# A change to a kernel

A Trainium2 kernel in raw Bass. Each change is traced through the code before it is run; then its result is given, and at the end why.

## The inputs

From the reference program:

~~~python
kernel_name = 'mk_gnn_resnorm_d4_gnn_r8_45e1c8'
~~~

The reference program's inputs, by name, type and shape:

~~~text
x: float32 [6250, 128]
src: int32 [106250]
dst: int32 [106250]
L0_gnn_W: float32 [128, 128]
L0_gnn_att_src: float32 [4, 32]
L0_gnn_att_dst: float32 [4, 32]
L0_gnn_bias: float32 [128]
L1_gnn_W1: float32 [128, 128]
L1_gnn_b1: float32 [128]
L1_gnn_W2: float32 [128, 1]
L1_gnn_b2: float32 [1]
L1_gnn_W4: float32 [128, 128]
L1_gnn_b4: float32 [128]
L2_gnn_Wq: float32 [128, 128]
L2_gnn_Wk: float32 [128, 128]
L2_gnn_Wv: float32 [128, 128]
L2_gnn_W_gcn: float32 [128, 128]
L2_gnn_b_gcn: float32 [128]
L2_gnn_W_lin: float32 [128, 128]
L2_gnn_b_lin: float32 [128]
L3_gnn_eps: float32 []
L3_gnn_W1: float32 [128, 128]
L3_gnn_b1: float32 [128]
L3_gnn_g1: float32 [128]
L3_gnn_be1: float32 [128]
L3_gnn_W2: float32 [128, 128]
L3_gnn_b2: float32 [128]
L3_gnn_g2: float32 [128]
L3_gnn_be2: float32 [128]
~~~

## The kernel

This version passes the check below. Parts that the changes do not touch are left out, as marked.

~~~python
import numpy as np
from contextlib import ExitStack
import concourse.bass as bass
from concourse import mybir
P = 128
N = 6250
E = 106250
D = 128
H = 4
HC = D // H
NB = -(-N // P)
LAST = N - (NB - 1) * P
CB = 7
NCH = NB // CB
# ... lines 15 to 29 left out
WS = D + H + 1
WAB = 2 * D
# ... lines 32 to 40 left out
class Chain:
    def __init__(self, eng, sem):
        self.eng, self.sem, self.n, self.i, self.per = eng, sem, 0, None, 0
# ... lines 44 to 51 left out
    def wait(self):
        self.eng.wait_ge(self.sem, self.n if self.i is None else self.i * self.per + self.n)
    def link(self, ins):
        self.mark(ins)
        self.wait()
def gnn(nc, a, out, table, rel):
    ctx = ExitStack()
    with ctx:
# ... lines 60 to 64 left out
        AB = sb("AB", [P, NB + 1, WAB])
        sums = sb("sums", [P, NB + 1, WS])
# ... lines 67 to 70 left out
        ABf = AB[:, :, :].rearrange("p b c -> p (b c)")
# ... lines 72 to 83 left out
        msg = sb("msg", [P, 2 * BT, WS])
# ... lines 85 to 119 left out
        den = sb("den", [P, CB, H])[:, :, :]
        top = sb("top", [P, 3 * H])
        bound = sb("bound", [P, NB, H])
        own = sb("own", [P, NB, H])
        scal = sb("scal", [P, 12])
        sx = sb("sx", [P, 1])
        bnst = sb("bnst", [P, NFM + 1, 6])
        bnmv = sb("bnmv", [P, 8])
        bank = [ctx.enter_context(nc.psum_tensor(f"bank{i}", [P, 512], F32)) for i in range(8)]
        semaphores = {}
        def sem(phase, name):
            key = f"{phase}_{name}"
            if key not in semaphores:
                semaphores[key] = nc.alloc_semaphore(key)
            return semaphores[key]
        def clear_semaphores():
            nc.clear_and_free_semaphores(list(semaphores.values()))
            semaphores.clear()
            nc.all_engine_barrier()
        def chunk(t, c, of=slice(None)):
            return t[:, bass.ds(c * CB, CB), of]
        def table_rows(l, c):
            return table[l].rearrange("(b p) c -> p b c", p=P)[:, bass.ds(c * CB, CB), :]
        def first_blocks(eng, tile, count):
            return nc.values_load_multi_w_load_instructions(
                blk[0:1, bass.ds(tile, count)], engines=[eng.engine], min_val=0, max_val=NB - 1,
                skip_runtime_bounds_check_because="every dst is below N")[1]
# ... lines 147 to 153 stand in the diff
            seq.wait()
            pass_gate(dve, S)
            for j in range(nb - 1):
                seq.mark(dve.bn_aggr(mv[:, h, j, :], stats[:, h, j, :]))
            seq.wait()
            pass_gate(dve, S)
            dve.bn_aggr(mv[:, h, nb - 1, :], stats[:, h, nb - 1, :]).then_inc(S("var"), 1)
        def root(act, S, m, h, nb):
            act.wait_ge(S("var"), m + 1)
            act.activation(rstd[:, h, 0:nb], mv[:, h, 0:nb, 1], ACT.Sqrt, bias=eps_ln[:, :]).then_inc(S("root"), 1)
        def scale_and_shift(dve, seq, S, m, h, nb, mask):
            r = rstd[:, h, 0:nb]
            dve.wait_ge(S("root"), m + 1)
            seq.link(dve.reciprocal(r, r))
            seq.link(dve.tensor_tensor(r, r, mask, ALU.mult))
            dve.scalar_tensor_tensor(shift[:, h, 0:nb], mv[:, h, 0:nb, 0], -1.0, r, op0=ALU.mult,
                                     op1=ALU.mult).then_inc(S("norm"), 1)
        def apply(act, S, m, h, nb, to, done):
            act.wait_ge(S("norm"), m + 1)
            for j in range(nb):
                act.activation(to(j), tmps[h][:, j:j + 1, :], ACT.Identity, scale=rstd[:, h, j:j + 1],
                               bias=shift[:, h, j:j + 1]).then_inc(S(done), 1)
        def in_turn(eng, step):
            with eng.Fori(0, NCH // 2) as g:
                step(g * 2, 0)
                step(g * 2 + 1, 1)
            step(NCH - 1, 0)
        def in_turn_counted(eng, seq, marks, step):
            with eng.Fori(0, NCH // 2) as g:
                seq.enter(g, 2 * marks)
                step(g * 2, 0)
                step(g * 2 + 1, 1)
                seq.leave(NCH // 2)
            step(NCH - 1, 0)
        def turn_chunk(pe, S, c, h, of, ready, more=0):
            for b, (lo, hi) in enumerate(((0, 4), (4, CB))):
# ... lines 190 to 192 left out
                for j in range(lo, hi):
                    t = pe.transpose(bank[b][:, (j - lo) * P:(j - lo + 1) * P], of[h][:, j, :], ident[:, :])
                t.then_inc(S("turned"), 1)
        def take_chunk(act, S, c, outs):
            act.wait_ge(S("out"), c * outs + 1)
            for b, (lo, hi) in enumerate(((0, 4), (4, CB))):
                act.wait_ge(S("turned"), c * 2 + b + 5)
                act.activation(xTs[:, lo:hi, :], bank[b][:, 0:(hi - lo) * P].rearrange("p (b c) -> p b c", c=P),
                               ACT.Copy).then_inc(S("xT"), 1)
        def prepare():
            def S(name):
                return sem("prep", name)
            dst_t = tmp[:, :, :].bitcast(I32)
            src_t = res[:, :, :].bitcast(I32)
            src_f = AB[:, 0:IC, 0:P]
            to_turn = [relv[:, c, :] for c in range(IC)] + [src_f[:, c, :] for c in range(IC)]
            loads = [(wA[:, 0:D], a["L0_gnn_W"]),
# ... lines 210 to 212 left out
                     (col["b2"][:, :], a["L1_gnn_b2"].partition_broadcast(P)),
                     (row["w2"][:, :], a["L1_gnn_W2"].rearrange("k o -> (k o)").partition_broadcast(P)),
                     (W["q"][:, :], a["L2_gnn_Wq"]), (W["k"][:, :], a["L2_gnn_Wk"]), (W["v"][:, :], a["L2_gnn_Wv"]),
                     (W["gcn"][:, :], a["L2_gnn_W_gcn"]), (W["lin"][:, :], a["L2_gnn_W_lin"]),
                     (W["w1"][:, :], a["L3_gnn_W1"]), (W["w2"][:, :], a["L3_gnn_W2"]),
                     (col["eps"][:, :], a["L3_gnn_eps"].partition_broadcast(P))]
            loads += [(row[r][:, :], a[name].partition_broadcast(P)) for r, name in
                      (("bias", "L0_gnn_bias"), ("b1", "L1_gnn_b1"), ("b4", "L1_gnn_b4"), ("blin", "L2_gnn_b_lin"))]
            loads += [(col[c][:, :], a[name].rearrange("(p o) -> p o", o=1)) for c, name in
                      (("bg", "L2_gnn_b_gcn"), ("lb1", "L3_gnn_b1"), ("g1", "L3_gnn_g1"), ("be1", "L3_gnn_be1"),
                       ("lb2", "L3_gnn_b2"), ("g2", "L3_gnn_g2"), ("be2", "L3_gnn_be2"))]
            with nc.Block() as block:
                @block.sync
                def _(sp):
                    sp.wait_ge(S("filled"), 1)
                    t0 = (IC - 1) * P
                    for v, name in ((dst_t, "dst"), (src_t, "src")):
                        e = a[name]
                        sp.dma_start(v[:, 0:IC - 1, :], e[0:t0 * P].rearrange("(c p e) -> p c e", p=P, e=P)).then_inc(S("idx"), 16)
                        sp.dma_start(v[0:FULL - t0, IC - 1, :], e[t0 * P:FULL * P].rearrange("(p e) -> p e", e=P)).then_inc(S("idx"), 16)
                        sp.dma_start(v[FULL - t0:FULL - t0 + 1, IC - 1, 0:REST],
                                     e[FULL * P:E].rearrange("(p e) -> p e", p=1)).then_inc(S("idx"), 16)
                    sp.dma_start(blk[0:1, BT:BT + FULL], a["dst"][0:FULL * P].rearrange("(t e) -> e t", e=P)[0:1, :],
                                 allow_slow_non_contiguous=True).then_inc(S("first"), 16)
                    sp.dma_start(blk[0:1, BT + FULL:BT + FULL + 1],
# ... lines 238 to 243 stand in the diff
                @block.gpsimd
                def _(pool):
                    seq = Chain(pool, S("pool"))
                    seq.mark(pool.memset(dst_t[:, IC - 1, :], FAR))
                    seq.mark(pool.memset(src_t[:, IC - 1, :], 0))
                    seq.mark(pool.memset(blk[:, :], 0))
                    seq.link(pool.memset(X[:, NB - 1, :], 0.0))
                    pool.sem_inc(S("filled"), 1)
                    seq.mark(pool.memset(ident[:, :], 0.0))
                    seq.mark(pool.memset(hmask[:, :], 1.0))
                    seq.mark(pool.memset(valid[:, :], 1.0))
                    seq.mark(pool.memset(ones[:, :], 1.0))
                    seq.mark(pool.memset(eps_ln[:, :], LN_EPS))
                    seq.mark(pool.iota(node[:, :], pattern=[[P, 2]], base=0, channel_multiplier=1,
                                       allow_small_or_imprecise_dtypes=True))
                    seq.link(pool.iota(iota[:, :], pattern=[[1, 2 * P]], base=0, channel_multiplier=0,
                                       allow_small_or_imprecise_dtypes=True))
                    seq.mark(pool.affine_select(out=ident[:, :], in_=ident[:, :], compare_op=ALU.not_equal, fill=1.0,
                                                base=0, pattern=[[-1, P]], channel_multiplier=1))
                    seq.mark(pool.affine_select(out=valid[:, NB - 1:NB], in_=valid[:, NB - 1:NB], compare_op=ALU.is_ge,
                                                fill=0.0, base=LAST - 1, pattern=[[0, 1]], channel_multiplier=-1))
                    seq.link(pool.affine_select(out=hmask[:, :], in_=hmask[:, :], compare_op=ALU.is_ge, fill=0.0,
                                                base=0, pattern=[[-HC, H]], channel_multiplier=1))
                    seq.link(pool.affine_select(out=hmask[:, :], in_=hmask[:, :], compare_op=ALU.is_ge, fill=0.0,
                                                base=HC - 1, pattern=[[HC, H]], channel_multiplier=-1))
                    pool.sem_inc(S("consts"), 1)
                    seq.mark(pool.memset(sums[:, :, :], 0.0))
                    seq.mark(pool.memset(AB[:, NB, :], 0.0))
                    seq.mark(pool.memset(rows[:, :, 2 * D:2 * D + 1], 1.0))
                    seq.mark(pool.memset(parts[:, NB, :, :], 0.0))
# ... lines 274 to 280 stand in the diff
                    act.wait_ge(S("wt"), 1)
                    act.activation(W["t"][:, :], bank[4][:, 0:P], ACT.Copy).then_inc(S("wt_sb"), 1)
                    act.activation(W["qT"][:, :], bank[4][:, P:2 * P], ACT.Copy).then_inc(S("wt_sb"), 1)
                    act.activation(W["kT"][:, :], bank[4][:, 2 * P:3 * P], ACT.Copy).then_inc(S("wt_sb"), 1)
                    act.activation(W["linT"][:, :], bank[4][:, 3 * P:4 * P], ACT.Copy).then_inc(S("wt_sb"), 1)
                    act.activation(W["w1T"][:, :], bank[5][:, 0:P], ACT.Copy).then_inc(S("wt_sb"), 1)
                    act.activation(W["w2T"][:, :], bank[5][:, P:2 * P], ACT.Copy).then_inc(S("wt_sb"), 1)
                    act.wait_ge(S("wp"), 1)
                    act.activation(wA[:, D:D + 2 * H], bank[6][:, 0:2 * H], ACT.Copy).then_inc(S("act"), 1)
                    act.activation(W["KQ"][:, :], bank[6][:, P:2 * P], ACT.Copy).then_inc(S("act"), 1)
                    act.activation(wG[:, :], bank[6][:, 2 * P:3 * P], ACT.Copy, scale=ALPHA).then_inc(S("act"), 1)
                    act.wait_ge(S("act"), 3)
                @block.tensor
                def _(pe):
                    pe.wait_ge(S("consts"), 1)
                    pe.wait_ge(S("weights"), 1)
                    for b, w in enumerate((wA[:, 0:D], W["q"][:, :], W["k"][:, :], W["lin"][:, :])):
                        pe.transpose(bank[4][:, b * P:(b + 1) * P], w, ident[:, :])
                    pe.transpose(bank[5][:, 0:P], W["w1"][:, :], ident[:, :])
                    pe.transpose(bank[5][:, P:2 * P], W["w2"][:, :], ident[:, :]).then_inc(S("wt"), 1)
                    pe.wait_ge(S("tof"), 1)
                    for j, v in enumerate(to_turn):
                        pe.transpose(bank[j // 4][:, (j % 4) * P:(j % 4 + 1) * P], v, ident[:, :]).then_inc(S("turned"), 1)
                    pe.wait_ge(S("wt_sb"), 6)
                    pe.wait_ge(S("att"), 1)
# ... lines 306 to 310 left out
                def _(dve):
                    seq = Chain(dve, S("dve"))
                    dve.wait_ge(S("idx"), 16 * 6)
                    seq.link(dve.tensor_scalar(firsti[:, :], dst_t[:, :, 0], N - 1, None, op0=ALU.min))
                    seq.link(dve.tensor_scalar(firsti[:, :], firsti[:, :], 7, 7, op0=ALU.logical_shift_right,
                                               op1=ALU.logical_shift_left))
                    seq.link(dve.tensor_copy(firstf[:, :], firsti[:, :]))
                    seq.mark(dve.tensor_copy(src_f, src_t))
                    seq.link(dve.tensor_tensor(relv[:, :, :], dst_t, firstf[:, :].unsqueeze(2).broadcast_to([P, IC, P]),
# ... lines 320 to 326 left out
                    seq.mark(dve.tensor_scalar(att[:, 0:H], hmask[:, :], col["as"][:, :], None, op0=ALU.mult))
                    seq.mark(dve.tensor_scalar(att[:, H:2 * H], hmask[:, :], col["ad"][:, :], None, op0=ALU.mult))
                    seq.link(dve.tensor_scalar(W["gram"][:, :], ones[:, :], col["bg"][:, :], None, op0=ALU.mult))
# ... lines 330 to 335 left out
                    seq.link(dve.scalar_tensor_tensor(row["blin"][:, :], bank[7][:, 0:P], ALPHA, row["blin"][:, :],
                                                      op0=ALU.mult, op1=ALU.add))
        def project():
            def S(name):
                return sem("proj", name)
            with nc.Block() as block:
                @block.tensor
                def _(pe):
                    pe.sem_inc(S("turned"), 1)
                    with pe.Fori(0, NCH) as c:
# ... lines 346 to 360 left out
                def _(act):
                    with act.Fori(0, NCH) as c:
                        act.wait_ge(S("turned"), c * CB + 1)
                        act.activation(res[:, :, :], chunk(X, c), ACT.Copy).then_inc(S("res"), 1)
                        for j in range(CB):
                            act.wait_ge(S("turned"), c * CB + j + 2)
                            act.activation(xT[:, j % 2, :], bank[j % 2][:, 0:P], ACT.Copy).then_inc(S("xT"), 1)
# ... lines 368 to 371 left out
                def _(dve):
                    seq = Chain(dve, S("dve"))
                    dve.sem_inc(S("out_free"), 2)
                    with dve.Fori(0, NCH) as c:
                        for j in range(CB):
                            dve.wait_ge(S("out"), c * CB + j + 1)
                            dve.tensor_copy(AB[:, bass.ds(c * CB + j, 1), 0:D + 2 * H],
                                            bank[2 + j % 2][:, 0:D + 2 * H].unsqueeze(1)).then_inc(S("out_free"), 1)
                    dve.wait_ge(S("out_free"), 2 + NB)
                    a_s, a_d = AB[:, 0:NB, D:D + H], AB[:, 0:NB, D + H:D + 2 * H]
                    dve.tensor_reduce(top[:, 0:H], a_s.rearrange("p b h -> p h b"), axis=AX.X, op=ALU.max).then_inc(S("top"), 1)
                    dve.wait_ge(S("topT"), 1)
                    seq.link(dve.tensor_reduce(top[0:H, H:H + 1], bank[4][0:H, 0:P], axis=AX.X, op=ALU.max))
                    dve.tensor_scalar(top[0:H, 2 * H:3 * H], ident[0:H, 0:H], top[0:H, H:H + 1], None,
                                      op0=ALU.mult).then_inc(S("diag"), 1)
                    seq.link(dve.tensor_tensor(own[:, :, :], a_s, a_d, ALU.add))
                    seq.mark(dve.scalar_tensor_tensor(own[:, :, :], own[:, :, :], SLOPE, own[:, :, :],
                                                      op0=ALU.mult, op1=ALU.max))
                    dve.wait_ge(S("gmax"), 1)
                    seq.link(dve.tensor_tensor(bound[:, :, :], a_d, bank[5][:, 0:H].unsqueeze(1).broadcast_to([P, NB, H]), ALU.add))
                    seq.link(dve.scalar_tensor_tensor(bound[:, :, :], bound[:, :, :], SLOPE, bound[:, :, :],
                                                      op0=ALU.mult, op1=ALU.max))
                    seq.link(dve.scalar_tensor_tensor(AB[:, 0:NB, D + 2 * H:D + 3 * H], bound[:, :, :], -RANGE, own[:, :, :],
                                                      op0=ALU.add, op1=ALU.max))
                    seq.link(dve.tensor_tensor(own[:, :, :], own[:, :, :], AB[:, 0:NB, D + 2 * H:D + 3 * H], ALU.subtract))
                    dve.sem_inc(S("selfz"), 1)
                    rest = AB[:, 0:NB, D + H:D + 3 * H]
                    left = tmp[:, :, :].rearrange("p c d -> p (c d)")[:, 0:NB * 2 * H].rearrange("p (b c) -> p b c", b=NB)
                    for part in range(3):
                        seq.link(dve.tensor_copy(parts[:, 0:NB, part, :], rest))
                        if part < 2:
                            seq.link(dve.tensor_tensor(left, rest, parts[:, 0:NB, part, :], ALU.subtract))
                            rest = left
                @block.sync
                def _(sp):
                    with sp.Fori(0, NCH) as c:
                        sp.wait_ge(S("out_free"), 2 + (c + 1) * CB)
                        sp.dma_start(table_rows(0, c), chunk(AB, c, slice(0, D + H))).then_inc(S("stored"), 16)
                    sp.wait_ge(S("stored"), 16 * NCH)
        def gather_all(pool, l, S, width, taken, before, extra):
# ... lines 412 to 418 left out
            with pool.Fori(1, ITERS) as i:
# ... lines 420 to 430 left out
        def stage_indices(act, S, i, q):
            act.activation(idx[:, q * BT:(q + 1) * BT], srcI[:, bass.ds(i * RT + (q + RB) * BT, BT)],
                           ACT.Copy).then_inc(S("staged"), 1)
# ... lines 434 to 436 left out
        def add_sums(dve, S, tile, k, block, width):
            dve.wait_ge(S("summed"), tile + 1)
            dve.wait_ge(S("added"), tile + 2)
            to = sums[:, bass.ds(block, 2), 0:width]
            dve.tensor_tensor(to, to, bank[4 + k % 2][:, 0:2 * width].rearrange("p (b c) -> p b c", b=2),
                              ALU.add).then_inc(S("added"), 1)
# ... lines 443 to 448 left out
        def load_rel(sp, S):
# ... lines 450 to 453 left out
            with sp.Fori(1, ITERS) as i:
# ... lines 455 to 460 left out
        def mark_edges(dve, S, to, s, q, rounds, b):
# ... lines 462 to 465 left out
            dve.tensor_scalar(to[:, q % 2, b, :], relB[:, q, :], node[:, b:b + 1], None,
# ... lines 467 to 475 left out
        def distance(act, S, t0, k, of, width):
            act.wait_ge(S("hot"), t0 + k + 1)
            act.activation(dist[:, k, 0:width], iota[:, 0:width], ACT.Abs, scale=-1.0,
                           bias=of[:, bass.ds(t0 + k, 1)]).then_inc(S("dist"), 1)
# ... lines 480 to 483 left out
        def sum_zeros(pe, S, width):
            for k in range(BT):
                sum_in_bank(pe, S, k, [ident[:, :]] * 2, iota[:, 0:1].broadcast_to([P, width]), width)
        def add_tile(dve, S, after, k, block, width):
            dve.wait_ge(S("summed"), after + 1)
            dve.wait_ge(S("added"), after + 1)
            to = sums[:, bass.ds(block, 2), 0:width]
            dve.tensor_tensor(to, to, bank[4 + k][:, 0:2 * width].rearrange("p (b c) -> p b c", b=2),
                              ALU.add).then_inc(S("added"), 1)
        def edges0():
            def S(name):
                return sem("e0", name)
            split = parts[:, :, :, :].rearrange("p b s c -> p b (s c)")
            with nc.Block() as block:
# ... lines 498 to 504 left out
                def _(pe):
                    sum_zeros(pe, S, WS)
# ... lines 507 to 509 left out
                    with pe.Fori(0, ITERS) as i:
                        first = first_blocks(pe, i * RT + 3 * BT, RT)
                        for q in range(RB):
# ... lines 513 to 515 left out
                            for k in range(BT):
# ... lines 517 to 519 left out
                                sum_in_bank(pe, S, k, [onehot[:, m + k, b * P:(b + 1) * P] for b in range(2)], msg[:, m + k, :], WS)
                @block.scalar
                def _(act):
# ... lines 523 to 538 left out
                    with act.Fori(0, ITERS) as i:
# ... lines 540 to 543 left out
                def _(dve):
                    dve.sem_inc(S("added"), 1)
                    seq = Chain(dve, S("dve"))
                    def scores(s, q, rounds, step):
                        sc, a_s = score[:, q % 2, :, :], rows[:, q * BT:(q + 1) * BT, D:D + H]
                        of_dst = ofdst[:, :, :]
                        if step == 0:
# ... lines 551 to 553 left out
                            seq.mark(dve.tensor_reduce(of_dst, bank[q % 2][:, 0:BT * 6 * H].rearrange("p (k s c) -> p k c s", k=BT, s=3),
                                                       axis=AX.X, op=ALU.add))
                        if step == 1:
                            seq.wait()
                            dve.wait_ge(S(f"landed{q}"), rounds * 16 * BT)
                            seq.mark(dve.tensor_tensor(sc, a_s, of_dst[:, :, 0:H], ALU.add))
                        if step == 2:
                            seq.wait()
                            seq.mark(dve.scalar_tensor_tensor(sc, sc, SLOPE, sc, op0=ALU.mult, op1=ALU.max))
                        if step == 3:
                            seq.wait()
# ... lines 565 to 570 left out
                    with dve.Fori(0, ITERS) as i:
                        seq.enter(i, 3 * RB)
                        first = first_blocks(dve, i * RT, RT)
                        for q in range(RB):
# ... lines 575 to 577 left out
                            def message(k):
                                if k == 0:
                                    dve.wait_ge(S("weighed"), i * RB + q + 1)
                                w = msg[:, m + k, D:D + H].unsqueeze(2).broadcast_to([P, H, HC])
                                dve.tensor_tensor(msg[:, m + k, 0:D].rearrange("p (h c) -> p h c", h=H),
                                                  rows[:, q * BT + k, 0:D].rearrange("p (h c) -> p h c", h=H), w,
                                                  ALU.mult).then_inc(S("msgs"), 1)
                            scores(*scored, 0)
                            mark_edges(dve, S, onehotTb, *marked, 0)
                            scores(*scored, 1)
                            mark_edges(dve, S, onehotTb, *marked, 1)
                            scores(*scored, 2)
                            for k in range(BT):
                                if k == 1:
                                    scores(*scored, 3)
                                add_tile(dve, S, t0 + k, k, first[q * BT + k], WS)
                                message(k)
                        seq.leave(ITERS)
                    blks = first_blocks(dve, ITERS * RT, BT)
                    for k in range(BT):
                        add_tile(dve, S, ITERS * RT + k, k, blks[k], WS)
        def nodes0():
            def S(name):
                return sem("n0", name)
            PAIRS = -(-CB // 2)
            with nc.Block() as block:
                @block.vector
                def _(dve):
                    seq = Chain(dve, S("dve"))
                    def sums_to_x(c, h):
                        t = tmps[h]
                        acc, w0 = chunk(sums, c, slice(0, D)), chunk(selfw, c)
# ... lines 610 to 637 stand in the diff
                    pe.sem_inc(S("out"), 1)
                    def step(c, h):
                        turn_chunk(pe, S, c, h, ress, "res", 2 * CB)
                        for p in range(PAIRS):
                            pe.wait_ge(S("xT"), c * 2 + p // 2 + 3)
                            pe.wait_ge(S("ab"), c * PAIRS + p + 1)
                            for j in range(2 * p, min(2 * p + 2, CB)):
                                to = bank[2 + p][:, (j % 2) * 2 * D:(j % 2 + 1) * 2 * D]
                                t = pe.matmul(to, xTs[:, j, :], wB[:, :], start=True, stop=True)
                            t.then_inc(S("out"), 1)
                    in_turn(pe, step)
                @block.scalar
                def _(act):
                    act.sem_inc(S("ab"), PAIRS)
                    act.sem_inc(S("xT"), 2)
                    act.sem_inc(S("res"), 2 * CB)
                    def step(c, h):
                        root(act, S, c, h, CB)
                        act.wait_ge(S("turned"), c * 2 + 2)
                        act.wait_ge(S("kept"), c + 1)
# ... lines 658 to 663 stand in the diff
                            act.wait_ge(S("out"), c * PAIRS + p + 2)
                            act.activation(AB[:, bass.ds(c * CB + 2 * p, n), :], bank[2 + p][:, 0:n * 2 * D].rearrange("p (b c) -> p b c", b=n),
                                           ACT.Copy).then_inc(S("ab"), 1)
                    step(0, 0)
                    with act.Fori(0, NCH // 2) as g:
                        for h in (1, 0):
                            step(g * 2 + 2 - h, h)
                            to_AB(g * 2 + 1 - h)
                    to_AB(NCH - 1)
                @block.sync
                def _(sp):
                    with sp.Fori(0, NCH) as c:
                        sp.wait_ge(S("kept"), c + 3)
                        sp.dma_start(table_rows(1, c)[:, :, D:2 * D], chunk(X, c)).then_inc(S("stored"), 16)
                        sp.wait_ge(S("ab"), (c + 2) * PAIRS)
                        sp.dma_start(table_rows(1, c)[:, :, 0:D], chunk(AB, c, slice(0, D))).then_inc(S("stored"), 16)
                    sp.wait_ge(S("stored"), 2 * 16 * NCH)
        def edges1():
            def S(name):
                return sem("e1", name)
            with nc.Block() as block:
                @block.gpsimd
                def _(pool):
                    gather_all(pool, 1, S, 2 * D, S("summed"), BT, True)
                @block.sync
# ... lines 689 to 691 left out
                def _(pe):
# ... lines 693 to 695 left out
                    for q in range(2):
                        spread(pe, S, q, q, blks[q * BT:(q + 1) * BT], onehotT, AB[:, :, 0:D], D)
                    with pe.Fori(0, ITERS) as i:
                        first = first_blocks(pe, i * RT + 3 * BT, RT)
                        for q in range(RB):
                            t0, m = i * RT + q * BT, (q % 2) * BT
                            pe.wait_ge(S("scored"), t0 + BT)
                            spread(pe, S, i * RB + q + 2, q, first[q * BT:(q + 1) * BT], onehotT, AB[:, :, 0:D], D)
# ... lines 704 to 709 left out
                def _(act):
                    def gates_and_onehot(s, q):
                        m = (q % 2) * BT
                        gate = score[:, q % 2, :, 0]
# ... lines 714 to 716 left out
                        act.activation(gate, logit[:, q % 2, :], ACT.Sigmoid, bias=col["b2"][:, :]).then_inc(S("gated"), 1)
                        distance(act, S, s * BT, 2, relF, 2 * P)
                        act.wait_ge(S("gated"), 2 * s + 3)
                        act.activation(minus[:, :], gate, ACT.Copy, scale=-1.0).then_inc(S("gated"), 1)
# ... lines 721 to 724 left out
                        for k in range(BT):
                            act.wait_ge(S("dist"), s * BT + k + 1)
                            act.activation(onehot[:, m + k, :], dist[:, k, :], ACT.Relu, scale=minus[:, k:k + 1],
                                           bias=gate[:, k:k + 1]).then_inc(S("hot"), 1)
# ... lines 729 to 731 left out
                    with act.Fori(0, ITERS) as i:
# ... lines 733 to 736 left out
                def _(dve):
# ... lines 738 to 744 left out
                    def logit_of(s, q, k):
                        if k == 0:
                            seq.wait()
# ... lines 748 to 750 left out
                        dve.scalar_tensor_tensor(d, d, 0.0, row["w2"][:, :], op0=ALU.max, op1=ALU.mult,
                                                 accum_out=logit[:, q % 2, k:k + 1]).then_inc(S("scored"), 1)
                    dve.tensor_tensor(AB[:, 0:NB, 0:D], AB[:, 0:NB, 0:D], row["b1"][:, :].unsqueeze(1).broadcast_to([P, NB, D]),
                                      ALU.add).then_inc(S("b1"), 1)
# ... lines 755 to 760 left out
                    with dve.Fori(0, ITERS) as i:
                        seq.enter(i, RB)
                        first = first_blocks(dve, i * RT, RT)
                        for q in range(RB):
                            t0, s, qn = i * RT + q * BT, i * RB + q + 1, (q + 1) % RB
                            marked = s + 1, (q + 2) % RB, i + (1 if q + 2 < RB else 2)
                            def add(k):
                                add_tile(dve, S, t0 + k, k, first[q * BT + k], D + 1)
                            add(0)
                            mark_edges(dve, S, onehotT, *marked, 0)
                            add(1)
                            mark_edges(dve, S, onehotT, *marked, 1)
                            difference(s, qn, i + (1 if q + 1 < RB else 2))
                            add(2)
                            logit_of(s, qn, 0)
                            logit_of(s, qn, 1)
                            add(3)
# ... lines 778 to 783 left out
        def nodes1():
            def S(name):
                return sem("n1", name)
            with nc.Block() as block:
                @block.vector
                def _(dve):
# ... lines 790 to 792 left out
                    seq.link(dve.reciprocal(dinv[:, :], dinv[:, :]))
                    def sums_to_x(c, h):
                        t = tmps[h]
                        dve.wait_ge(S("res"), (c + 1) * CB)
                        seq.link(dve.scalar_tensor_tensor(t, chunk(sums, c, slice(D, D + 1)).broadcast_to([P, CB, D]), 1.0, chunk(X, c),
                                                          op0=ALU.add, op1=ALU.mult))
                        dve.tensor_tensor(t, t, chunk(sums, c, slice(0, D)), ALU.subtract).then_inc(S("sums_used"), 1)
                        dve.wait_ge(S("sums_used"), c + 1)
                        dve.wait_ge(S("times_degree"), c + 1)
                        seq.link(dve.tensor_tensor(t, t, chunk(AB, c, slice(D, 2 * D)), ALU.add))
                        moments(dve, seq, S, h, CB)
                        scale_and_shift(dve, seq, S, c, h, CB, valid[:, bass.ds(c * CB, CB)])
                    in_turn_counted(dve, seq, 2 + 2 * CB - 1 + 2, sums_to_x)
                @block.gpsimd
                def _(pool):
                    pool.sem_inc(S("kept"), 2)
                    def times_degree(c):
                        r4 = chunk(AB, c, slice(D, 2 * D))
                        pool.tensor_tensor(r4, r4, row["b4"][:, :].unsqueeze(1).broadcast_to([P, CB, D]), ALU.add).then_inc(S("b4"), 1)
                        pool.wait_ge(S("b4"), c + 1)
                        pool.tensor_tensor(r4, r4, degree[:, bass.ds(c * CB, CB)].unsqueeze(2).broadcast_to([P, CB, D]),
                                           ALU.mult).then_inc(S("times_degree"), 1)
                    def keep(c, h):
                        pool.wait_ge(S("res"), (c + 3) * CB)
                        pool.tensor_copy(chunk(X, c), ress[h]).then_inc(S("kept"), 1)
                    times_degree(0)
                    with pool.Fori(0, NCH // 2) as g:
                        for h in range(2):
                            times_degree(g * 2 + h + 1)
                            keep(g * 2 + h, h)
                    keep(NCH - 1, 0)
                    pool.wait_ge(S("kept"), NCH + 2)
                @block.tensor
                def _(pe):
                    zero = iota[:, 0:1].broadcast_to([P, P])
# ... lines 828 to 830 left out
                    def step(c, h):
                        for j in range(CB):
                            pe.wait_ge(S("res"), (c + 2) * CB + j + 1)
                            pe.matmul(bank[6][:, 0:P], ress[h][:, j, :], ress[h][:, j, :], start=False, stop=False, skip_group_check=True)
                            t = pe.matmul(bank[7][:, 0:1], ress[h][:, j, :], ones[:, 0:1], start=False, stop=False, skip_group_check=True)
                        t.then_inc(S("gram_used"), 1)
                    in_turn(pe, step)
# ... lines 838 to 841 left out
                def _(act):
# ... lines 843 to 845 left out
                    def step(c, h):
                        root(act, S, c, h, CB)
                        act.wait_ge(S("gram_used"), c + 1)
                        act.wait_ge(S("kept"), c + 1)
                        pass_gate(act, S)
                        apply(act, S, c, h, CB, lambda j: ress[h][:, j:j + 1, :], "res")
                        act.wait_ge(S("sums_used"), c + 1)
                        act.activation(chunk(sums, c), zeros(CB, WS), ACT.Copy).then_inc(S("cleared"), 1)
                        for j in range(CB):
                            act.wait_ge(S("res"), (c + 2) * CB + j + 1)
                            act.activation(AB[:, bass.ds(c * CB + j, 1), D:2 * D], ress[h][:, j:j + 1, :], ACT.Copy,
                                           scale=dinv[:, bass.ds(c * CB + j, 1)]).then_inc(S("scaled"), 1)
                    in_turn(act, step)
                @block.sync
                def _(sp):
                    with sp.Fori(0, NCH) as c:
                        sp.wait_ge(S("scaled"), (c + 1) * CB)
                        sp.dma_start(table_rows(2, c), chunk(AB, c, slice(D, 2 * D))).then_inc(S("stored"), 16)
                    sp.wait_ge(S("stored"), 16 * NCH)
        def plain_edge_loops(S, l, before, beside):
            def loop(name, eng, body):
# ... lines 867 to 871 left out
                if beside:
                    with eng.Fori(0, NB) as i:
                        body(i, lambda q: beside(name, eng, i, q))
                with eng.Fori(NB if beside else 0, ITERS) as i:
# ... lines 876 to 910 left out
        def edges2():
            def S(name):
                return sem("e2", name)
# ... lines 914 to 929 left out
            def mix_act(act):
                act.activation(W["gram"][:, :], bank[6][:, 0:P], ACT.Copy).then_inc(S("gram_sb"), 1)
                act.activation(sx[:, :], bank[7][:, 0:1], ACT.Copy).then_inc(S("gram_sb"), 1)
                act.wait_ge(S("squares"), 2)
                act.activation(W["gv"][:, :], bank[0][:, 2 * P:3 * P], ACT.Copy).then_inc(S("gv"), 1)
# ... lines 935 to 937 left out
                act.activation(W["gv"][:, :], bank[4][:, 0:P], ACT.Copy).then_inc(S("attnT_sb"), 1)
                act.wait_ge(S("wx"), 1)
                act.activation(wX[:, 0:D], bank[5][:, 0:P], ACT.Copy, scale=BETA * (1 - ALPHA)).then_inc(S("wX"), 1)
            def mix_dve(dve):
                seq = Chain(dve, S("dve"))
                seq.mark(dve.scalar_tensor_tensor(wX[:, D:2 * D], W["linT"][:, :], (1 - BETA) * (1 - ALPHA), ident[:, :],
                                                  op0=ALU.mult, op1=ALU.add))
                dve.wait_ge(S("gw"), 1)
                for b, k in enumerate("qk"):
                    dve.scalar_tensor_tensor(tmp[:, b, :], bank[0][:, b * P:(b + 1) * P], 1.0, W[k][:, :], op0=ALU.mult,
                                             op1=ALU.mult, accum_out=scal[:, b:b + 1]).then_inc(S("squares"), 1)
                dve.wait_ge(S("roots"), 1)
                seq.link(dve.scalar_tensor_tensor(scal[:, 4:5], scal[:, 2:3], float(D), scal[:, 3:4], op0=ALU.mult, op1=ALU.mult))
                seq.link(dve.reciprocal(scal[:, 5:6], scal[:, 4:5]))
                dve.wait_ge(S("u"), 1)
                seq.mark(dve.tensor_scalar(wX[:, 2 * D:2 * D + 1], bank[1][:, 0:1], scal[:, 5:6], None, op0=ALU.mult))
                dve.wait_ge(S("kv"), 1)
                seq.link(dve.scalar_tensor_tensor(W["t"][:, :], bank[3][:, 0:P], scal[:, 5:6], W["v"][:, :],
                                                  op0=ALU.mult, op1=ALU.add))
# ... lines 957 to 961 left out
            def terms_in_x(name, eng, b, q):
                if name == "act":
                    if q == 0:
                        eng.wait_ge(S("turned"), b + 1)
                        eng.activation(res[:, 0:1, :], X[:, bass.ds(b, 1), :], ACT.Copy).then_inc(S("res"), 1)
                    if q == 1:
                        eng.wait_ge(S("turned"), b + 2)
                        eng.activation(xT[:, 0, :], bank[0][:, 0:P], ACT.Copy).then_inc(S("xT"), 1)
                    if q == 2:
                        eng.wait_ge(S("out"), b + 1)
                        eng.activation(AB[:, bass.ds(b, 1), 0:D], bank[1][:, D:2 * D].unsqueeze(1), ACT.Copy).then_inc(S("lin"), 1)
# ... lines 973 to 983 left out
                if name == "dve" and q == 3:
                    eng.wait_ge(S("lin"), b + 1)
                    eng.tensor_scalar(scal[:, 6:7], bank[1][:, 2 * D:2 * D + 1], 1.0, None, op0=ALU.add).then_inc(S("scale"), 1)
# ... lines 987 to 989 left out
                    to = AB[:, bass.ds(b, 1), 0:D]
                    eng.scalar_tensor_tensor(to, bank[1][:, 0:D].unsqueeze(1), scal[:, 7:8], to, op0=ALU.mult,
                                             op1=ALU.add).then_inc(S("combined"), 1)
            plain_edge_loops(S, 2, before, terms_in_x)
        def nodes2():
            def S(name):
                return sem("n2", name)
            HALVES = ((0, 4), (4, CB))
            with nc.Block() as block:
                @block.vector
                def _(dve):
                    seq = Chain(dve, S("dve"))
                    def gcn_input(c, h):
                        dve.wait_ge(S("turned"), c * 2 + 2)
                        dve.tensor_tensor(ress[h], chunk(sums, c, slice(0, D)), chunk(AB, c, slice(D, 2 * D)),
                                          ALU.add).then_inc(S("gcn_in"), 1)
                    def add_gcn(c, h):
                        dve.wait_ge(S("res"), (c + 1) * CB)
                        for b, (lo, hi) in enumerate(HALVES):
# ... lines 1009 to 1011 left out
                            for j in range(lo, hi):
                                seq.mark(dve.scalar_tensor_tensor(
                                    tmps[h][:, j:j + 1, :], bank[2 + 2 * h + b][:, (j - lo) * D:(j - lo + 1) * D].unsqueeze(1),
                                    dinv[:, bass.ds(c * CB + j, 1)], AB[:, bass.ds(c * CB + j, 1), 0:D], op0=ALU.mult, op1=ALU.add))
                        seq.wait()
                        dve.sem_inc(S("out_used"), 1)
                        moments(dve, seq, S, h, CB)
                    def step(c, h, more):
                        add_gcn(c, h)
                        if more:
                            gcn_input(c + 2, h)
                        scale_and_shift(dve, seq, S, c, h, CB, valid[:, bass.ds(c * CB, CB)])
                    gcn_input(0, 0)
                    gcn_input(1, 1)
                    with dve.Fori(0, (NCH - 3) // 2) as g:
# ... lines 1027 to 1034 left out
                def _(pool):
                    with pool.Fori(0, NCH) as c:
                        pool.wait_ge(S("gcn_in"), c + 1)
                        pool.tensor_copy(chunk(sums, c), zeros(CB, WS)).then_inc(S("cleared"), 1)
                    pool.wait_ge(S("cleared"), NCH)
                @block.tensor
                def _(pe):
                    pe.sem_inc(S("turned"), 4)
                    pe.sem_inc(S("out"), 1)
                    def step(c, h):
                        pe.wait_ge(S("gcn_in"), c + 1)
                        pass_gate(pe, S)
                        turn_chunk(pe, S, c, h, ress, None)
                        pe.wait_ge(S("out_used"), c + 1)
                        pass_gate(pe, S)
                        for b, (lo, hi) in enumerate(HALVES):
                            pe.wait_ge(S("xT"), c * 2 + b + 3)
                            for j in range(lo, hi):
                                t = pe.matmul(bank[2 + 2 * h + b][:, (j - lo) * D:(j - lo + 1) * D], xTs[:, j, :], wG[:, :],
                                              start=True, stop=True)
                            t.then_inc(S("out"), 1)
                    in_turn(pe, step)
                @block.scalar
                def _(act):
# ... lines 1059 to 1066 left out
                    with act.Fori(0, (NCH - 3) // 2) as g:
# ... lines 1068 to 1075 left out
                def _(sp):
                    with sp.Fori(0, NCH) as c:
                        sp.wait_ge(S("res"), (c + 3) * CB)
                        sp.dma_start(table_rows(3, c), chunk(X, c)).then_inc(S("stored"), 16)
# ... lines 1080 to 1082 left out
        def nodes3():
            def S(name):
                return sem("n3", name)
            def products(eng, step):
                with eng.Fori(0, NFM // 2) as g:
# ... lines 1088 to 1092 left out
            with nc.Block() as block:
                @block.vector
                def _(dve):
                    seq = Chain(dve, S("dve"))
                    def batch_stats(layer):
                        def step(m, width, b):
                            dve.wait_ge(S("y" + layer), 2 + m + 1)
                            dve.bn_stats(bnst[:, bass.ds(m, 1), :].rearrange("p o c -> p (o c)"),
                                         HT[1][:, bass.ds(m * FM, width)]).then_inc(S("st" + layer), 1)
# ... lines 1102 to 1105 left out
                        seq.link(dve.reciprocal(bnmv[:, 3:4], bnmv[:, 2:3]))
                        seq.link(dve.tensor_tensor(bnmv[:, 4:5], bnmv[:, 3:4], col["g" + layer][:, :], ALU.mult))
                        seq.link(dve.tensor_tensor(bnmv[:, 6:7], bnmv[:, 0:1], bnmv[:, 4:5], ALU.mult))
                        dve.tensor_tensor(bnmv[:, 5:6], col["be" + layer][:, :], bnmv[:, 6:7], ALU.subtract).then_inc(S("bn" + layer), 1)
                    seq.link(dve.tensor_scalar(col["eps"][:, :], col["eps"][:, :], 1.0, None, op0=ALU.add))
                    def own_and_sums(c, h):
                        dve.wait_ge(S("turned"), c * 2 + 2)
                        dve.scalar_tensor_tensor(ress[h], chunk(X, c), col["eps"][:, :], chunk(sums, c, slice(0, D)),
                                                 op0=ALU.mult, op1=ALU.add).then_inc(S("h"), 1)
                    in_turn(dve, own_and_sums)
                    batch_stats("1")
                    batch_stats("2")
                    def to_x(c, h):
                        dve.wait_ge(S("done"), (c + 1) * CB)
                        for b, (lo, hi) in enumerate(HALVES):
# ... lines 1121 to 1123 left out
                            seq.mark(dve.tensor_tensor(tmps[h][:, lo:hi, :], X[:, bass.ds(c * CB + lo, hi - lo), :],
                                                       bank[4 * h + b][:, 0:(hi - lo) * P].rearrange("p (k f) -> p k f", f=P), ALU.add))
                        seq.wait()
# ... lines 1127 to 1129 left out
                    in_turn_counted(dve, seq, 2 + 2 * CB - 1 + 2, to_x)
                @block.tensor
                def _(pe):
# ... lines 1133 to 1137 left out
                    in_turn(pe, turn_input)
                    def product(layer, w):
                        def step(m, width, b):
                            if layer == "2":
                                pe.wait_ge(S("relu1"), m + 1)
                            pe.wait_ge(S("y" + layer), m + 1)
                            pe.matmul(bank[2 + b][:, 0:width], w[:, :], HT[0][:, bass.ds(m * FM, width)],
                                      start=True, stop=True).then_inc(S("p" + layer), 1)
# ... lines 1146 to 1157 left out
                    in_turn(pe, turn_back)
                @block.scalar
                def _(act):
# ... lines 1161 to 1165 left out
                    def take_input(c, h):
                        for b, (lo, hi) in enumerate(HALVES):
                            act.wait_ge(S("turned"), c * 2 + b + 5)
                            act.activation(HT[0][:, bass.ds((c * CB + lo) * P, (hi - lo) * P)], bank[b][:, 0:(hi - lo) * P],
                                           ACT.Copy).then_inc(S("xT"), 1)
                    in_turn(act, take_input)
                    def product(layer):
                        def step(m, width, b):
                            act.wait_ge(S("p" + layer), m + 1)
                            act.activation(HT[1][:, bass.ds(m * FM, width)], bank[2 + b][:, 0:width], ACT.Identity,
                                           bias=col["lb" + layer][:, :]).then_inc(S("y" + layer), 1)
# ... lines 1177 to 1197 left out
                    with act.Fori(0, (NCH - 3) // 2) as g:
# ... lines 1199 to 1206 left out
                def _(sp):
                    whole = out[0:(NB - 1) * P].rearrange("(b p) c -> p b c", p=P)
                    with sp.Fori(0, NCH - 1) as c:
                        sp.wait_ge(S("done"), (c + 3) * CB)
                        sp.dma_start(whole[:, bass.ds(c * CB, CB), :], chunk(X, c)).then_inc(S("wrote"), 16)
# ... lines 1212 to 1245 left out
~~~

## The check

Each version is built for the chip and then run in the instruction-level simulator with its race detector on. The run must end, and the outputs must be finite and agree with the reference within bounds. A version can fail by a data race, a semaphore race, a deadlock, NaN or inf, wrong values, a read of memory that it has not written, or a refusal by the build. The simulator fills memory that was never written with NaN and refuses most reads of bytes that still belong to an earlier tile.

## Change 1, to the kernel above

~~~diff
--- before.py
+++ after.py
@@ -147,7 +147,9 @@
         def zeros(k, width):
             return iota[:, 0:1].unsqueeze(2).broadcast_to([P, k, width])
         def pass_gate(eng, S):
-            eng.sem_inc(S("gate" + str(eng.engine)[-4:]), 1)
+            name = {nc.vector.engine: "dve_gate", nc.gpsimd.engine: "pool_gate", nc.scalar.engine: "act_gate",
+                    nc.tensor.engine: "pe_gate"}[eng.engine]
+            eng.sem_inc(S(name), 1)
         def moments(dve, seq, S, h, nb):
             for j in range(nb):
                 seq.mark(dve.bn_stats(stats[:, h, j, :], tmps[h][:, j, :]))
@@ -238,6 +240,8 @@
                                  a["dst"][FULL * P:FULL * P + 1].rearrange("(p e) -> p e", p=1)).then_inc(S("first"), 16)
                     sp.dma_start(X[:, 0:NB - 1, :], a["x"][0:(NB - 1) * P].rearrange("(b p) c -> p b c", p=P)).then_inc(S("x"), 16)
                     sp.dma_start(X[0:LAST, NB - 1, :], a["x"][(NB - 1) * P:N]).then_inc(S("x"), 16)
+                    for to, of in loads[1::2]:
+                        sp.dma_start(to, of).then_inc(S("w"), 16)
                     sp.wait_ge(S("relb"), 1)
                     sp.dma_start(rel.rearrange("(c p e) -> p c e", p=P, e=P), relb[:, :, :]).then_inc(S("x"), 16)
                     sp.wait_ge(S("x"), 48)
@@ -274,7 +278,7 @@
                     seq.link(pool.memset(msg[:, :, WS - 1:WS], 1.0))
                 @block.scalar
                 def _(act):
-                    for to, of in loads:
+                    for to, of in loads[0::2]:
                         act.dma_start(to, of).then_inc(S("w"), 16)
                     act.wait_ge(S("w"), 16 * len(loads))
                     act.sem_inc(S("weights"), 1)
@@ -610,28 +614,33 @@
                         dve.wait_ge(S("res"), (c + 1) * CB)
                         seq.mark(dve.tensor_tensor(den, chunk(sums, c, slice(D, D + H)), w0, ALU.add))
                         for_heads = t.rearrange("p b (h c) -> p b h c", h=H)
-                        seq.link(dve.tensor_tensor(for_heads, chunk(AB, c, slice(0, D)).rearrange("p b (h c) -> p b h c", h=H),
-                                                   w0.unsqueeze(3).broadcast_to([P, CB, H, HC]), ALU.mult))
+                        dve.wait_ge(S("own_part"), c + 1)
+                        seq.link(dve.tensor_tensor(t, chunk(AB, c, slice(0, D)), acc, ALU.add))
                         seq.mark(dve.reciprocal(den, den))
-                        seq.link(dve.tensor_tensor(t, t, acc, ALU.add))
                         dve.tensor_copy(degree[:, bass.ds(c * CB, CB)].unsqueeze(2), chunk(sums, c, slice(WS - 1, WS))).then_inc(S("sums_used"), 1)
                         seq.link(dve.tensor_tensor(for_heads, for_heads, den.unsqueeze(3).broadcast_to([P, CB, H, HC]), ALU.mult))
                         seq.link(dve.tensor_tensor(t, t, row["bias"][:, :].unsqueeze(1).broadcast_to([P, CB, D]), ALU.add))
                         seq.link(dve.scalar_tensor_tensor(t, t, 0.0, chunk(X, c), op0=ALU.max, op1=ALU.add))
                         moments(dve, seq, S, h, CB)
                         scale_and_shift(dve, seq, S, c, h, CB, valid[:, bass.ds(c * CB, CB)])
-                    in_turn_counted(dve, seq, 7 + 2 * CB - 1 + 2, sums_to_x)
+                    in_turn_counted(dve, seq, 6 + 2 * CB - 1 + 2, sums_to_x)
                 @block.gpsimd
                 def _(pool):
                     pool.sem_inc(S("kept"), 2)
-                    def step(c, h):
-                        pool.wait_ge(S("sums_used"), c + 1)
-                        pool.tensor_copy(chunk(sums, c), zeros(CB, WS)).then_inc(S("cleared"), 1)
+                    def own_part(c):
+                        xw = chunk(AB, c, slice(0, D)).rearrange("p b (h c) -> p b h c", h=H)
+                        pool.tensor_tensor(xw, xw, chunk(selfw, c).unsqueeze(3).broadcast_to([P, CB, H, HC]),
+                                           ALU.mult).then_inc(S("own_part"), 1)
+                    def keep(c, h):
                         pool.wait_ge(S("res"), (c + 3) * CB)
                         pool.tensor_copy(chunk(X, c), ress[h]).then_inc(S("kept"), 1)
-                    in_turn(pool, step)
+                    own_part(0)
+                    with pool.Fori(0, NCH // 2) as g:
+                        for h in range(2):
+                            own_part(g * 2 + h + 1)
+                            keep(g * 2 + h, h)
+                    keep(NCH - 1, 0)
                     pool.wait_ge(S("kept"), NCH + 2)
-                    pool.wait_ge(S("cleared"), NCH)
                 @block.tensor
                 def _(pe):
                     pe.sem_inc(S("turned"), 4)
@@ -658,6 +667,8 @@
                         pass_gate(act, S)
                         apply(act, S, c, h, CB, lambda j: ress[h][:, j:j + 1, :], "res")
                         take_chunk(act, S, c, PAIRS)
+                        act.wait_ge(S("sums_used"), c + 1)
+                        act.activation(chunk(sums, c), zeros(CB, WS), ACT.Copy).then_inc(S("cleared"), 1)
                     def to_AB(c):
                         for p in range(PAIRS):
                             n = min(2, CB - 2 * p)
~~~

### Trace

1. The diff, in order.
   - `pass_gate`: the semaphore name now comes from a dict keyed by `eng.engine` ("dve_gate", "pool_gate", "act_gate", "pe_gate").
   - prepare, sync: issues `loads[1::2]`, +16 each on `w`, after the two `X` loads and before the wait on `relb`.
   - prepare, scalar: issues `loads[0::2]`; its wait stays at `16 * len(loads)`.
   - nodes0, vector: the multiply of `AB` by `w0` goes; a wait on `own_part` comes in; `t = AB + acc` takes that place, ahead of `reciprocal(den, den)`; the `t + acc` link after the reciprocal goes; the mark count changes from 7 to 6 in its first term.
   - nodes0, gpsimd: the clearing of `sums` goes with both its waits; `own_part` scales `AB[:, :, 0:D]` in place by `selfw`; `keep` holds the copy into `X`; the final wait on `cleared` goes.
   - nodes0, scalar: after `take_chunk`, waits on `sums_used` and clears the chunk of `sums`.

2. Gate names. `sem(phase, name)` makes one semaphore per key, and the four values differ. Printed callers pass dve, act and pe, all among the dict's keys. Does any printed semaphore share a name such as "dve_gate"? The chains use "dve" and "pool", which are different keys. No printed wait reads a gate. This closes.

3. Split loads. Indices 0, 2, 4... go to act and 1, 3, 5... to sync, so each destination is written once. Can `act.wait_ge(S("w"), 16 * len(loads))` be met early by the other queue's increments? The threshold is the sum of all increments, so every engine share of every load must have arrived. The Trainium skill's DMA page warns about intermediate counts from DMAs sharing a semaphore; this wait uses no intermediate value. `act.sem_inc(S("weights"), 1)` follows it, and PE waits `weights` before its transposes.
   Can sync stall first? Its only printed wait ahead of these loads is `filled`, which gpsimd increments after four memsets that wait on no load. Its `x` wait of 48 still counts two `X` loads and one `rel` store. Plain loads are legal on both queues. This closes for the printed lines; some DVE waits in prepare are left out.

4. gpsimd order in nodes0. NB = 49 and NCH = 7, so `Fori(0, 3)`. Issued: own_part(0); g=0: own_part(1), keep(0,0), own_part(2), keep(1,1); g=1: own_part(3), keep(2,0), own_part(4), keep(3,1); g=2: own_part(5), keep(4,0), own_part(6), keep(5,1); then keep(6,0). Seven own parts, seven keeps.
   Does keep block a needed own part? keep(0,0) waits `res` >= 21, which is 14 seeded plus the seven of apply(0). Apply(0) needs DVE chunk 0, which needs `own_part` >= 1, already issued. DVE chunk 2 needs `own_part` >= 3, issued after keep(0,0), which does not need chunk 2. ACT at c=2 waits `kept` >= 3, met by keep(0,0) above the seed of 2. At the end keep(6,0) waits `res` >= 63 = 14 + 49. No cycle.

5. The in-place write of `AB`. `xw` is SBUF and `selfw` is broadcast as a second SBUF tensor input; GpSimd touches no PSUM here. Chunk c is scaled once. The DVE reader comes after `dve.wait_ge(S("own_part"), c + 1)`. ACT overwrites the chunk in `to_AB(c)` only after `out`, which follows xT, apply(c), `norm` and so the linked DVE add that read `AB`. Read and later overwrite are ordered.

6. The ACT clear. `sums_used` rises on the degree copy. The other readers of that `sums` chunk are the den addition and `t = AB + acc`. `seq.link(dve.tensor_tensor(t, ...))` waits for both marks before DVE goes on to the copy. So count c+1 covers all three readers. At c=0 the wait is 1, at c=6 it is 7; ACT sees it after apply(c), for which DVE has already passed the copy. No stall. For the removed `cleared` wait, whether the block's end covers the last clear is not visible in printed lines; ACT's later `ab` increments follow the clear on ACT's strict FIFO, and sync waits for `ab`. No fault is claimed here.

7. Mark count. den is mark 1, `t` add 2, reciprocal 3, head multiply 4, bias 5, max-and-add 6. `moments` has seven bn_stats and six marked bn_aggr, 13 = 2*7-1. `scale_and_shift` has two links. Total 21 = 6 + 14 - 1 + 2. The chain's arithmetic agrees.

8. The DVE waits around `den`, now in order:
   - `seq.mark(dve.tensor_tensor(den, ...))`: n = 1.
   - `seq.link(dve.tensor_tensor(t, ...))`: n = 2 and wait for 2. den's sum is visible.
   - `seq.mark(dve.reciprocal(den, den))`: n = 3, no wait, since `link` is `mark` followed by `wait`.
   - `dve.tensor_copy(degree...)`, incrementing `sums_used`; no wait.
   - `seq.link(dve.tensor_tensor(for_heads, for_heads, den..., ALU.mult))`: reads den; its wait for 4 comes after it.
   
   Is anything between the reciprocal and the multiply waiting for count 3? Formerly `seq.link(dve.tensor_tensor(t, t, acc, ALU.add))` stood there; its trailing wait covered the reciprocal's mark as well as its own. That line is removed, and its replacement was put before the reciprocal. `sums_used` is an increment, not a wait, and DVE does not wait on it before the multiply. The hole occurs in every trip: c=0, c=3 and c=6 alike.

9. Does queue order close it? The Trainium skill's VectorE page says the drain does not make a same-engine read after write safe and that such an edge needs a semaphore. It also reports that one intervening DVE op removed the stale read in measurement, and the degree copy is such an op. That bears on the value likely seen, not on a semaphore ordering the two accesses. In the printed code every other read of a chained result, such as `seq.link(dve.reciprocal(r, r))` before its multiply, has a wait in front. The race detector therefore has a write of `den` by the reciprocal and a read of `den` by the multiply with no completion wait linking them.

10. Remaining write-after-read edges: `t` is first written after `res` >= (c+1)*7, at c=2 the value 21, so apply(0) has released that half. The next chunk's den write comes after the head multiply's link. Both close.

11. Weighing: the load split, gpsimd interleave, in-place `AB`, ACT clear and mark count all hold on printed lines. The one fault is the lost wait between `reciprocal(den, den)` and the multiply that reads `den`. It is met in nodes0's first chunk and does not depend on the schedule. Values may well be right with the copy in between, so the forecast is a reported data race on `den`, not wrong numbers.

Verdict before the run: it fails with a data race (chance of passing: 6 in 100).

### Result

The version failed with a data race.

~~~text
RaceCondition: Single-core race (core 0)
READ(den) without proper synchronization with prior op WRITE(den) which is DVE instruction #3015, but this READ is only synchronized with DVE instructions through #3014.
Prior Instruction I-2084 : DVE Reciprocal wait:S[n0_dve]>=R[DVE_tmp_2081] out=[dt.float32@den_set:[[28, 128], [1, 28]]] in=[dt.float32@den_set:[[28, 128], [1, 28]]]  update:S[n0_dve]++1
Current Instruction I-2094 : DVE TensorTensor out=[dt.float32@tmp_set:[[896, 128], [1, 896]]] in=[dt.float32@tmp_set:[[896, 128], [1, 896]], dt.float32@den_set:[[28, 128], [1, 28], [0, 32]]] op=AluOpType.mult  update:S[n0_dve]++1
~~~

## Trying a fix

Step 8 found this fault: the message's WRITE(den), DVE #3015, is `seq.mark(dve.reciprocal(den, den))`, and its READ is the head multiply, synchronized only through #3014. The reciprocal needs its own completion wait; `seq.link` supplies it without adding a mark.

~~~diff
--- before.py
+++ after.py
@@ -617,5 +617,5 @@
                         dve.wait_ge(S("own_part"), c + 1)
                         seq.link(dve.tensor_tensor(t, chunk(AB, c, slice(0, D)), acc, ALU.add))
-                        seq.mark(dve.reciprocal(den, den))
+                        seq.link(dve.reciprocal(den, den))
                         dve.tensor_copy(degree[:, bass.ds(c * CB, CB)].unsqueeze(2), chunk(sums, c, slice(WS - 1, WS))).then_inc(S("sums_used"), 1)
                         seq.link(dve.tensor_tensor(for_heads, for_heads, den.unsqueeze(3).broadcast_to([P, CB, H, HC]), ALU.mult))
~~~

`link` is `mark` plus a wait, so DVE waits for count 3 before the copy and the multiply, and `den` is settled when read. The marks per chunk stay 21, so `in_turn_counted` still agrees. The wait depends only on DVE's own earlier instructions, so no cycle arises. What remains is a second fault behind the first: the clear of `sums` on ACT, or one in left-out lines. Chance of passing: 88 in 100.

The patched version passed the check.

The run confirms that waiting on the reciprocal removes the race on `den` and that the check reports no second fault; the patched version was not run on a chip. The patch cures the fault and keeps the whole change. It orders slightly more than needed: the `degree` copy now waits for the reciprocal too, as it did before the change. A `seq.wait()` between the copy and the head multiply would leave the copy without that wait.

## Why change 1 failed

`seq.mark` increments the chain's semaphore without waiting, and the trailing wait of a later `seq.link` comes too late for the instruction inside that link. A result marked this way therefore needs a wait or an explicit drain before its reader is issued. Before the change, the trailing wait of `seq.link(dve.tensor_tensor(t, t, acc, ALU.add))` supplied it.

The rule comes from the message, and the Trainium skill's VectorE page agrees that the drain does not make a same-engine read after write safe. That page also measured that one intervening DVE op removed the stale read, and the copy into `degree` is one, so harm on a chip is unclear (not run).

The trace in hindsight. The forecast was right. Steps 8 and 9 decided it and hold: the first found the lost wait, the second named the same write and read of `den` as the message does. The pass of the patched version bears out, under the simulator only, what the trace closed on the split loads, the in-place write of `AB` and the ACT clear. Step 3 left some DVE waits in prepare open because they are not printed, and step 6 the block's end.

To carry over. When a change moves or removes a chained instruction that both marks and waits, list which earlier marks its trailing wait covered, and check that each reader of those results still has a wait or an explicit drain in front of it.
